# A change to a kernel

A Trainium2 kernel in raw Bass. Each change is traced through the code before it is run; then its result is given, and at the end why.

## The inputs

From the reference program:

~~~python
kernel_name = 'mk_metaformer_d1_conv_nchw256_r4_6d8907'
~~~

The reference program's inputs, by name, type and shape:

~~~text
x: float32 [32, 64, 56, 56]
L0_conv_move1_bias: float32 [64]
L0_conv_w3: float32 [64, 64, 3, 3]
L0_conv_bn1_gamma: float32 [64]
L0_conv_bn1_beta: float32 [64]
L0_conv_bn1_mean: float32 [64]
L0_conv_bn1_var: float32 [64]
L0_conv_prelu1_move: float32 [64]
L0_conv_prelu1_slope: float32 [64]
L0_conv_prelu1_bias: float32 [64]
L0_conv_move2_bias: float32 [64]
L0_conv_w_pw: float32 [64, 64, 1, 1]
L0_conv_bn2_gamma: float32 [64]
L0_conv_bn2_beta: float32 [64]
L0_conv_bn2_mean: float32 [64]
L0_conv_bn2_var: float32 [64]
L0_conv_prelu2_move: float32 [64]
L0_conv_prelu2_slope: float32 [64]
L0_conv_prelu2_bias: float32 [64]
L0_ffn_gate_w: float32 [64, 8]
L0_ffn_gate_b: float32 [8]
L0_ffn_w1: float32 [8, 64, 256]
L0_ffn_b1: float32 [8, 256]
L0_ffn_w2: float32 [8, 256, 64]
L0_ffn_b2: float32 [8, 64]
~~~

## The kernel

This version passes the check below. Parts that the changes do not touch are left out, as marked.

~~~python
import concourse.bass as bass
from concourse import mybir
from contextlib import ExitStack
def metaformer_kernel(nc, x, move1, w3, g1, be1, mu1, va1, pm1, ps1, pb1, move2, w_pw,
                      g2, be2, mu2, va2, pm2, ps2, pb2, gate_w, gate_b, w1, b1, w2, b2, out):
    fp32, bf16 = mybir.dt.float32, mybir.dt.bfloat16
    i32, u32 = mybir.dt.int32, mybir.dt.uint32
    ALU, ACT, AX = mybir.AluOpType, mybir.ActivationFunctionType, mybir.AxisListType
    ds = bass.ds
    IMAGES, C, H, W = x.shape
    E, _, F = w1.shape
    HW = H * W
    PAIRS = IMAGES // 2
    P = 2 * C
    TOKENS = IMAGES * HW
    CAPACITY = -(-5 * TOKENS // (4 * E))
    CHUNK_ROWS = 8
    NCH = H // CHUNK_ROWS
    CW = CHUNK_ROWS * W
    TILES = -(-HW // P)
    LAST = HW - (TILES - 1) * P
    SLOTS = 2 * TILES
    assert 2 * LAST == P
    GROUP = 4
    RGROUP = 3
    NG = -(-TILES // RGROUP)
    ME = 2 * E
    GW = P + 2 * E
    HP, WP = H + 2, W + 2
    TAPS = 9
    XBUF, ZBUF = 4, 3
    GATE, TOKEN, KIND = C, C + 1, C + 2
    UNIT = C + 3
    PLACE = 4
    WIDE = 3 * C
    SUPER = 256
    SUB = SUPER // P
    TP = TOKENS // 2
    GROUPS = E * (E + 1) // 2
    group_at = [e * (2 * E + 1 - e) // 2 for e in range(E + 1)]
    NSUP = (TP + GROUPS * (SUPER - 1)) // SUPER
    BLOCKS0 = (HW + GROUPS * (SUPER - 1)) // SUPER
    BLOCKS1 = -(-HW // SUPER)
    BLOCKS = BLOCKS0 + BLOCKS1 * (PAIRS - 1)
    PACK = 1 << (HW + SUPER).bit_length()
    MID = 128
    assert NSUP - MID <= 256 and PACK * NSUP < 1 << 24
    HC = F // C
    KT = F // P
    WCOLS = F + 2 * KT * C + 2 * KT + 1
    W2_AT, B1_AT, B2_AT = F, F + 2 * KT * C, F + 2 * KT * C + 2 * KT
    RING = 8
    STRIDE = 12
    LOAD_AT, STORE_AFTER, ADD_AT, LAG = 63, 19, 62, 13
    GROUPS_AT = (5, 6, 7, 8, 9, 10, 11)
    SIDE = 2 * STRIDE
    ROUNDS = 7
# ... lines 58 to 60 left out
    PIECES = (13, 12)
    assert sum(PIECES) == TILES and PIECES[0] * GROUPS + GROUPS <= 512
    FILL_ROW, OPEN_ROW = 32, 64
    KROWS = OPEN_ROW + 1
    piece_at = [sum(PIECES[:q]) for q in range(len(PIECES))]
    NPIECE = len(PIECES)
    EPS_C, EPS_T, EPS_BN = 1e-6, 1e-5, 1e-5
    LIMIT = 10000.0
    last_chunk = [min(((min((g + 1) * RGROUP * P, HW)) - 1) // CW, NCH - 1) for g in range(NG)]
    group_tiles = [list(range(g * RGROUP, min((g + 1) * RGROUP, TILES))) for g in range(NG)]
    assert group_tiles[-1] == [TILES - 1]
    scatters = [len(tiles) for tiles in group_tiles]
    group_slot = [min(c + 2, NCH + 1) for c in last_chunk]
    NROWS = BLOCKS * SUPER
    SPARE = RING * SUB * P + 1
    rows = nc.dram_tensor("pairs_by_group", (PLACE * (NROWS + 1), UNIT), fp32).ap()
    row_pairs = rows[PLACE:, :].rearrange("(r u) w -> r (u w)", u=PLACE)[:, 0:2 * UNIT]
    done = nc.dram_tensor("results_by_pair", (PLACE * (SPARE + TP), C), fp32).ap()
    done_pairs = done[PLACE * SPARE:, :].rearrange("(t u) c -> t (u c)", u=PLACE)[:, 0:P]
    wtab = nc.dram_tensor("weights_by_group", (GROUPS, P, WCOLS), fp32).ap()
    x2d = nc.dram_tensor("block_output", (PAIRS, P, HW), fp32).ap()
    x_v = x.rearrange("(n i) c h w -> n (i c) (h w)", i=2)
    out_v = out.rearrange("(n i) c h w -> n (i c) (h w)", i=2)
    PJ = 28
    PP = HW // PJ
# ... lines 86 to 88 left out
    with ctx:
        def sb(name, shape, dt=fp32):
            return ctx.enter_context(nc.sbuf_tensor(name, shape, dt))
        def sem(name):
            return ctx.enter_context(nc.semaphore(name))
        taken = {}
        def part_of(t, p, *shape):
            n = 1
            for d in shape:
                n *= d
            at = taken.get(t.name, 0)
            taken[t.name] = at + n
            names = "abc"[:len(shape)]
            dims = {k: d for k, d in zip(names, shape)}
            return t[0:p, at:at + n].rearrange(f"p ({' '.join(names)}) -> p {' '.join(names)}", **dims)
        X = sb("X", [P, XBUF * HW])
        Z = sb("Z", [P, ZBUF * HW])
        S1 = sb("S1", [P, 2, HP, WP], bf16)
        X2 = sb("X2", [P, TILES * P])
        ROWS = sb("ROWS", [P, 2, TILES, 3 * UNIT])
        SQ = sb("SQ", [P, 2, CW])
        N1S = sb("N1", [P, 2 * CW])
        N2S = sb("N2", [P, 2 * CW])
        N1, N2 = (t[:].rearrange("p (k w) -> p k w", k=2) for t in (N1S, N2S))
        S2 = sb("S2", [P, 2, CW], bf16)
        VAR1 = sb("VAR1", [2 * NCH, CW])
        RA1 = sb("RA1", [2 * NCH, CW])
        RB1 = sb("RB1", [2 * NCH, CW])
        RSTD1 = sb("RSTD1", [2 * NCH, CW])
        SSQ = sb("SSQ", [P, 2, SLOTS])
        SQR = sb("SQR", [P, 2, RGROUP, P])
        LOGS = sb("LOGS", [P, 2, SLOTS, E])
        var2, r0, ra, rb, rst = (sb(n, [P, SLOTS]) for n in ("var2", "r0", "ra", "rb", "rst"))
        mx, imin, ssum, prob, posn = (
            sb(n, [P, SLOTS]) for n in ("mx", "imin", "ssum", "prob", "posn"))
        rowid, newid, part, own, smaller, larger, swapped, group = (
            sb(n, [P, TILES]) for n in ("rowid", "newid", "part", "own", "smaller", "larger", "swapped", "group"))
        rowi, parti, owni = (sb(n, [P, TILES], i32) for n in ("rowi", "parti", "owni"))
        onegroup = sb("onegroup", [P, TILES, GROUPS], bf16)
        rowsel2 = sb("rowsel2", [P, PIECES[0], GROUPS])
        onenew = sb("onenew", [P, TILES, GROUPS], bf16)
        tile_tot2 = sb("tile_tot2", [KROWS, GROUPS], bf16)
        fill, opened, grown, upto, jump, every = (
            sb(n, [P, GROUPS]) for n in ("fill", "opened", "grown", "upto", "jump", "every"))
        addi = sb("addi", [P, GROUPS], i32)
        newb = sb("newb", [P, GROUPS], bf16)
        used = sb("used", [P, 1])
        logit = sb("logit", [P, SLOTS, E])
        shifted = sb("shifted", [P, SLOTS, E])
        expo = sb("expo", [P, SLOTS, E])
        cand = logit
        rowsel = sb("rowsel", [P, SLOTS, E])
        onehot = sb("onehot", [P, SLOTS, E], bf16)
        tile_tot = sb("tile_tot", [SLOTS, E], bf16)
        idx = sb("idx", [P, 2, TILES], u32)
        base = sb("base", [P, E])
# ... lines 145 to 159 left out
        WB = sb("WB", [P, TAPS + 1, P], bf16)
        W3 = part_of(X2, P, C * TAPS)
        ABSW = part_of(X2, P, C * TAPS)
        SW = part_of(X2, P, TAPS + 1, P)
        WPW = sb("WPW", [P, C])
        ABSP = sb("ABSP", [P, C])
        PARAMS = ("va1", "va2", "g1", "g2", "be1", "be2", "mu1", "mu2",
                  "pm1", "pm2", "pb1", "pb2", "ps1", "ps2", "move1", "move2")
        NPAR = len(PARAMS)
        PROWS = NPAR + E * HC + E
        prow = sb("prow", [PROWS, P])
        par = sb("par", [P, PROWS])
        cst = sb("cst", [P, 32])
        biasrow = sb("biasrow", [KROWS, RGROUP, GW], bf16)
        RT = part_of(X, P, RING, SUB, 2 * UNIT)
        RTH = RT.rearrange("p r j (h w) -> p r j h w", h=2)
        XT = part_of(X, P, 2, SUPER)
        HB = part_of(X, P, 2, HC, SUPER)
        WR = part_of(X, P, RING, WCOLS)
        YS = part_of(X, P, 2, SUPER)
        Y2 = part_of(N1S, P, SUB, P)
        SGN = part_of(N1S, P, SUB, P)
        PAIRNO = sb("PAIRNO", [P, RING, SUB], u32)
        SPARES = sb("SPARES", [P, RING, SUB])
        FINITE = part_of(N1S, P, SUB, P).bitcast(i32)
        RES = part_of(X, P, RING, SUB, WIDE)
        PAD = sb("PAD", [P, 2, UNIT])
        BB = sb("BB", [P, GROUPS, 2 * KT + 1])
        RX = ROWS[:].rearrange("p a k r -> p (a k r)")
        kinds = part_of(N2S, 1, NSUP)
        bank = [ctx.enter_context(nc.psum_tensor(f"bank{n}", [P, 512], fp32)) for n in range(8)]
        CEN, VARP, CONV, PW, SPREAD, PRE = bank[0], bank[1], bank[2:4], bank[4], bank[5], bank[7]
        second = [g > 0 and group_slot[g] == group_slot[g - 1] for g in range(NG)]
        ROWP = [PRE if second[g] else bank[6] for g in range(NG)]
        TOT0, SUM0 = SLOTS * E, SLOTS * E + E
        TOT2, SUM2 = SUM0 + E, PIECES[0] * GROUPS
        s_param = sem("param_loaded")
        s_gate = sem("gate_loaded")
        s_w = sem("conv_weights_loaded")
        s_fill = sem("constants_filled")
        s_zero = sem("zeroed")
        s_absw = sem("abs_weights")
        s_sgn = sem("sign_weights")
        s_setp = sem("setup_products")
        s_setstep = sem("setup_step")
        s_setsd = sem("setup_sqrt")
        s_const = sem("channel_constants")
        s_x = [sem("x_even_loaded"), sem("x_odd_loaded")]
        s_cen = sem("centered")
        s_xc = sem("centered_copied")
        s_sq = sem("squared")
        s_vp = sem("variance_partial")
        s_v1 = sem("variance_read")
        s_sd1 = sem("rstd_guess_ready")
        s_nw = sem("newton_step")
        s_r1 = sem("rstd_ready")
        s_bc = sem("rstd_spread")
        s_xn = sem("normalized")
        s_s1 = sem("sign1_ready")
        s_cv = sem("conv_done")
        s_z1 = sem("sum1_ready")
        s_n1 = sem("negative1_ready")
        s_q1 = sem("prelu1_ready")
        s_s2 = sem("sign2_ready")
        s_pw = sem("pointwise_done")
        s_z2 = sem("sum2_ready")
        s_n2 = sem("negative2_ready")
        s_q2 = sem("prelu2_ready")
        s_gw = sem("gate_weights_ready")
        s_br = sem("bias_row_ready")
        s_x2 = sem("block_ready")
        s_tr = sem("rows_transposed")
        s_st = sem("row_stats_ready")
        s_lr = sem("logits_read")
        s_route = sem("route_step")
        s_rv = sem("row_variance")
        s_rs = sem("row_std")
        s_sh = sem("logits_shifted")
        s_ex = sem("exponentials")
        s_oh = sem("onehot_ready")
        s_tt = sem("tile_totals")
        s_of = sem("tile_offsets")
        s_pf = sem("prefix_ready")
        s_og = sem("group_onehot_ready")
        s_ng = sem("new_blocks_ready")
        s_nb = sem("new_blocks_selected")
        s_t2 = sem("group_tile_totals")
        s_t2c = sem("group_totals_copied")
        s_pq = sem("group_prefix_ready")
        s_pv = sem("group_prefix_read")
        s_x2s = [sem(f"block_stored_{j}") for j in range(NCH)]
        s_rr = sem("rows_routed")
        s_sl = sem("rows_scaled")
        s_rw = sem("rows_widened")
        s_sc = [[sem(f"scattered_{'even' if k == 0 else 'odd'}_{g}") for g in range(NG)] for k in range(2)]
        s_pad = sem("blocks_cleared")
        s_rt = [sem(f"super_rows_loaded_{k}") for k in range(RING)]
        s_bb = sem("expert_biases_ready")
        s_wtab = sem("weights_by_group_written")
# ... lines 259 to 278 left out
        FILLS = 26
        GATE_AT = 3 * P
        VAR_STEP = 3
        ROUTE_AT = (0, 0, 5, 7, 8, 11, 12, 14, 14, 14, 15, 17, 17, 18, 24, 24, 27, 31)
        SLICES = 5
        NROUTE = ROUTE_AT[-1]
        GSTEPS = 4
        def wait(eng, s, count):
            if isinstance(count, int) and count <= 0:
                return
            eng.wait_ge(s, count)
        def wait_apart(eng, s, count):
            wait(eng, s, count)
            if not isinstance(count, int):
                eng.sem_inc(s_past, 1)
        def super_tiles(eng, first, end, one):
            passes = (end - first) // RING
            if passes:
                with eng.Fori(0, passes) as n:
                    for u in range(RING):
                        one(n * RING + (first + u), (first + u) % RING)
            for k in range(first + passes * RING, end):
                one(k, k % RING)
        class Pair:
            def __init__(self, n, odd):
                self.n, self.odd = n, odd
            def x(self, c=0, width=HW):
                return ds((self.n % XBUF) * HW + c, width)
            def z(self, c=0, width=CW):
                return ds((self.n % ZBUF) * HW + c, width)
        def software_pipeline(eng, stage, constants=None):
            def run(i, odd):
                pick = lambda k: Pair(i + k, (odd + k) % 2)
                static = isinstance(i, int)
                ok = lambda k: not static or 0 <= i + k < PAIRS
                stage(*(pick(k) if ok(k) else None for k in (2, 1, 0, -1, -2)))
# ... lines 315 to 324 left out
        def hidden(q):
            return (bank[2][:, 0:SUPER], bank[3][:, 0:SUPER], bank[2][:, SUPER:2 * SUPER], bank[4][:, 0:SUPER])[q]
        def image_bank(odd, g):
            return bank[1] if (odd + g) % 2 == 0 else bank[6]
        def units(p):
            return ROWS[:, p.odd].rearrange("p k (u w) -> p k u w", w=UNIT)
        def T3(odd):
            w = PJ * P
            return Z[0:PP, odd * w:odd * w + w]
        def centered(c, alone):
            return SPREAD if alone and c % 2 else CEN
        WTAB_DMAS = E * (2 + 2 * KT) + 1
        INV, BIAS, ABSM, S_, OMS, OM1, NB1P = 0, 2, 4, 6, 8, 9, 11
        B1P, CA, SG2, B2P, NB2P, CB, TS, TA, TBB = 10, 12, 13, 14, 15, 16, 18, 20, 22
        col = lambda k, n=1: cst[:, k:k + n]
        prm = lambda name, n=1: par[:, PARAMS.index(name):PARAMS.index(name) + n]
        @block.gpsimd
        def _(pool):
            n = [0]
            def step(ins):
                n[0] += 1
                ins.then_inc(s_fill, 1)
            def fence():
                pool.wait_ge(s_fill, n[0])
# ... lines 349 to 400 left out
            def vector_clear(c, rou, old):
                if old and c == 0:
                    wait_apart(pool, s_rr, old.n + 1)
                if rou and c == 2:
                    wait_apart(pool, s_sh, rou.n + 1)
                if rou and c in (3, 5, 6):
                    wait_apart(pool, s_route, rou.n * NROUTE + ROUTE_AT[{3: 5, 5: 11, 6: 14}[c]])
                if rou and c == 4:
                    wait_apart(pool, s_sl, rou.n * SLICES + SLICES - 1)
            def add_block(p, j):
                wait_apart(pool, s_q2, p.n * NCH + j + 1)
                wait_apart(pool, s_x2s[j], p.n * 16)
                old = next(g for g in range(NG) if last_chunk[g] >= j and (g + 1) * RGROUP * P >= (j + 1) * CW
                           or g == NG - 1)
                wait(pool, s_tr, (p.n - 1) * NG + old + 1)
                pool.tensor_tensor(X2[:, j * CW:(j + 1) * CW], Z[:, p.z(j * CW)], X[:, p.x(j * CW, CW)],
                                   ALU.add).then_inc(s_x2, 1)
            def scatter_tiles(p, first, end):
                for k in range(first, end):
                    m = P if k < TILES - 1 else LAST
                    pool.indirect_dma_start(
                        rows, bass.IndirectOffsetOnAxis(ap=idx[0:m, p.odd, k:k + 1], axis=0),
                        ROWS[0:m, p.odd, k, :], None).then_inc(s_sc[p.odd][k // RGROUP], 16)
            def one_pass(con, rou, sca):
                for c in range(NCH):
                    late, j = (con, c - 1) if c else (rou, NCH - 1)
                    if sca and c:
                        if c == 1:
                            wait_apart(pool, s_rr, sca.n + 1)
                            wait_apart(pool, s_rw, sca.n + 1)
                            wait_apart(pool, s_pad, sca.n * 16 + 16)
                        scatter_tiles(sca, (c - 1) * TILES // (NCH - 1), c * TILES // (NCH - 1))
                    if late:
                        vector_clear(c, rou, sca)
                        add_block(late, j)
            def run(i, odd):
                pick = lambda k: Pair(i + k, (odd + k) % 2) if not isinstance(i, int) or 0 <= i + k < PAIRS else None
                one_pass(pick(0), pick(-1), pick(-2))
# ... lines 439 to 445 left out
            def scatter_super(k, u):
                wait_apart(pool, s_wide, k + 1)
                for j in range(SUB):
                    pool.indirect_dma_start(
                        done, bass.IndirectOffsetOnAxis(ap=PAIRNO[:, u, j:j + 1], axis=0),
                        RES[:, u, j, :], None,
                    ).then_inc(s_back[u], 16)
            super_tiles(pool, 0, NSUP, scatter_super)
        @block.sync
        def _(sp):
            def load(p):
                sp.dma_start(X[:, p.x()], x_v[ds(p.n, 1)].rearrange("a p m -> (a p) m")).then_inc(s_x[p.odd], 16)
# ... lines 458 to 467 left out
            def load_block(q, odd):
                if isinstance(q, int) and q == 0:
                    for j in range(NCH):
                        sp.wait_ge(s_x2s[j], 16 * PAIRS)
                sp.dma_start(RX[:, odd * HW:odd * HW + HW], x2d[ds(q, 1)].rearrange("a p m -> (a p) m")).then_inc(s_rx[odd], 16)
# ... lines 473 to 476 left out
            def clear_blocks(n):
                at, m = (n * BLOCKS1 + BLOCKS0 - BLOCKS1, BLOCKS1) if n else (0, BLOCKS0)
                wait(sp, s_pad, n * 16)
                sp.dma_start(row_pairs[at * SUPER:(at + m) * SUPER, :].rearrange("(b p) c -> p b c", p=P),
                             PAD[:].rearrange("p j c -> p (j c)").unsqueeze(1).to_broadcast([P, m * SUB, 2 * UNIT])
                             ).then_inc(s_pad, 16)
            def store_block(n, j):
                c = slice(j * CW, (j + 1) * CW)
                wait(sp, s_x2, n * NCH + j + 1)
                sp.dma_start(x2d[n, :, c], X2[:, c]).then_inc(s_x2s[j], 16)
            def group_weights(e):
                g, m = slice(group_at[e], group_at[e + 1]), E - e
                sp.dma_start(wtab[g, 0:C, 0:F], w1[e:e + 1].to_broadcast([m, C, F])).then_inc(s_wtab, 16)
                sp.dma_start(wtab[g, C:P, 0:F], w1[e:E]).then_inc(s_wtab, 16)
                for t in range(KT):
                    rest = w2[e:E, t * P:(t + 1) * P, :]
                    for h, part in ((0, rest[0:1].to_broadcast([m, P, C])), (1, rest)):
                        at = W2_AT + (h * KT + t) * C
                        sp.dma_start(wtab[g, :, at:at + C], part).then_inc(s_wtab, 16)
# ... lines 496 to 510 left out
            for k in range(2):
                for g in range(NG):
                    sp.wait_ge(s_sc[k][g], 16 * scatters[g] * (PAIRS // 2))
            first_rows = row_pairs[0:NSUP * SUPER, :].rearrange("(b r) c -> r c b", r=SUPER)
            sp.dma_start(kinds[:, :], first_rows[0, KIND:KIND + 1, :], allow_slow_non_contiguous=True).then_inc(s_kind, 16)
            def load_rows(k, u):
                sp.dma_start(RT[:, u], row_pairs[ds(k * SUPER, SUPER), :].rearrange("(p j) c -> p j c", j=SUB)).then_inc(s_rt[u], 16)
            def load_weights(k, u):
                group = sp.value_load(kinds[0:1, ds(k, 1)].bitcast(i32), min_val=0, max_val=GROUPS - 1)
                sp.dma_start(WR[:, u], wtab[ds(group, 1)].rearrange("a p w -> (a p) w")).then_inc(s_rt[u], 16)
            def super_tile(k, u):
                wait_apart(sp, s_res, k - RING + 1)
                load_rows(k, u)
                load_weights(k, u)
            def results_back(q, odd):
                last = LOAD_AT - LAG + odd * STRIDE
                for u in range(RING):
                    wait_apart(sp, s_back[u], (q - odd) * (SIDE * 16 * SUB // RING // 2) + ((last - u) // RING + 1) * (16 * SUB))
# ... lines 529 to 536 left out
            def load3(q, odd):
                results_back(q, odd)
                wait(sp, s_c3, NG3 * (q - 1))
                sp.dma_start(T3(odd).rearrange("p (j c) -> p j c", c=P), done_v[ds(q, 1)].rearrange("a p j c -> (a p) j c")).then_inc(s_in3[odd], 16)
            def reload(q, odd):
                wait(sp, s_out[odd], (q - odd) * 8)
                load_block(q, odd)
            def store3(q, odd):
                wait(sp, s_c3, NG3 * (q + 1))
                sp.dma_start(out_v[ds(q, 1)].rearrange("a p m -> (a p) m"),
                             RX[:, odd * HW:odd * HW + HW]).then_inc(s_out[odd], 16)
            def two_pairs(i, first=False):
                for r in range(SIDE):
                    k = LOAD_AT + r
                    super_tile(i * SIDE + k, k % RING)
                    for odd in range(2):
                        if r == odd * STRIDE:
                            load3(i * 2 + odd, odd)
                            if not first:
                                reload(i * 2 + odd, odd)
                        if (r - STORE_AFTER - odd * STRIDE) % SIDE == 0 and not (first and r < STORE_AFTER):
                            store3(i * 2 + odd if r >= STORE_AFTER + odd * STRIDE else i * 2 + odd - 2, odd)
# ... lines 559 to 567 left out
            for u in range(RING):
                sp.wait_ge(s_back[u], 16 * SUB * len(range(u, NSUP, RING)))
            load3(q + 1, 1)
            reload(q + 1, 1)
# ... lines 572 to 576 left out
        def _(pe):
            mm = nc.tensor.matmul
            pe.wait_ge(s_fill, FILLS)
            def parameters():
                pe.wait_ge(s_setstep, 1)
                nc.tensor.transpose(PRE[0:P, 0:PROWS], prow[:, :], ident[0:PROWS, 0:PROWS]).then_inc(s_setp, 1)
            def sign_weights():
                pe.wait_ge(s_gate, 48)
                mm(PW[:, GATE_AT:GATE_AT + E], center[:, :], gw2[:, :], start=True, stop=True)
                pe.wait_ge(s_sgn, 4)
                for t0 in range(0, TAPS + 1, GROUP):
                    bk = (CONV[0], CONV[1], PW)[t0 // GROUP]
                    for t in range(t0, min(t0 + GROUP, TAPS + 1)):
                        last = nc.tensor.transpose(bk[:, (t - t0) * P:(t - t0 + 1) * P], SW[:, t, :], ident[:, :])
                    last.then_inc(s_setp, 1)
            def bias_row():
                pe.wait_ge(s_gw, 1)
                mm(PRE[0:KROWS, 0:GW], col(CB).to_broadcast([P, KROWS]), row_weights[:, :],
                   start=True, stop=True).then_inc(s_setp, 1)
            def center_chunk(cen, c, alone):
                wait(pe, s_sq, cen.n * NCH + c - alone)
                mm(centered(c, alone)[:, 0:CW], center[:, :], X[:, cen.x(c * CW, CW)],
                   start=True, stop=True).then_inc(s_cen, 1)
                if alone and c == 3:
                    parameters()
                if alone and c == 4:
                    sign_weights()
                if alone and c == NCH - 1:
                    bias_row()
# ... lines 606 to 618 left out
            def one_pass(cen, nor, con, rou, old):
                alone = not (nor or con)
                for c in range(NCH):
# ... lines 622 to 647 left out
                    if for_rows:
                        for g in range(NG):
                            if group_slot[g] != rows_slot:
                                continue
                            wait(pe, s_x2, for_rows.n * NCH + last_chunk[g] + 1)
                            before = [b for b in range(g) if second[b] == second[g]]
                            if second[g] and not before:
                                wait(pe, s_pv, for_rows.n * NPIECE)
                            else:
                                wait(pe, s_st, for_rows.n * NG + (before[-1] + 1 if before else 0))
                            if g == 0 and isinstance(for_rows.n, int) and for_rows.n == 0:
                                pe.wait_ge(s_br, 1)
                            m = len(group_tiles[g])
                            mm(ROWP[g][:, 0:m * GW], ones[0:KROWS, :], biasrow[:, 0:m, :].rearrange("p k w -> p (k w)"),
                               start=True, stop=False)
                            for k in group_tiles[g]:
                                at = k % RGROUP * GW
                                last = mm(ROWP[g][:, at:at + GW], X2[:, k * P:(k + 1) * P],
                                          row_weights[:, :], start=False, stop=k == group_tiles[g][-1])
                            last.then_inc(s_tr, 1)
                    if rou and c == 5:
# ... lines 669 to 699 left out
            PT, YT, YB = bank[0], bank[5], bank[7]
# ... lines 701 to 739 left out
            def image_group(q, odd, g):
                if g == 0:
                    wait(pe, s_in3[odd], (q - odd) * 8 + 16)
                wait(pe, s_c3, q * NG3 + g - 1)
                for j in range(GROUP):
                    t = (g * GROUP + j) * P
                    last = nc.tensor.transpose(image_bank(odd, g)[:, j * PP:(j + 1) * PP], T3(odd)[:, t:t + P], ident[0:PP, 0:PP])
                last.then_inc(s_t3, 1)
            super_pass(2, 2)
            super_tiles(pe, 3, ADD_AT, super_pass)
            def two_pairs(i):
                for r in range(SIDE):
                    k = ADD_AT + r
                    super_pass(i * SIDE + k, k % RING)
                    if r % STRIDE in GROUPS_AT:
                        image_group(i * 2 + r // STRIDE, r // STRIDE, GROUPS_AT.index(r % STRIDE))
            two_pairs(0)
            with pe.Fori(0, ROUNDS - 1) as i_n:
# ... lines 758 to 767 left out
        def _(act):
            A = nc.scalar.activation
# ... lines 770 to 780 left out
            def one_pass(cen, nor, con, rou, old):
                for c in range(NCH):
# ... lines 783 to 788 left out
                    if cen:
                        act.wait_ge(s_cen, cen.n * NCH + c + 1)
                        wait_apart(act, s_x2, (cen.n - ZBUF) * NCH + c + 1)
                        src = centered(c, not (nor or con))[:, 0:CW]
                        A(Z[:, cen.z(c * CW)], src, ACT.Copy).then_inc(s_xc, 1)
                        wait(act, s_vp, cen.n * NCH + c - 1)
                        A(SQ[:, (cen.odd + c) % 2, :], src, ACT.Square).then_inc(s_sq, 1)
                        if not (nor or con) and c == 2:
                            act.wait_ge(s_setstep, VAR_STEP)
                            A(col(TS, 2), col(TA, 2), ACT.Abs_reciprocal_sqrt).then_inc(s_setsd, 1)
                    if nor and c == 0:
                        wait_apart(act, s_sd1, nor.n + 1)
                        A(RB1[:, :], RA1[:, :], ACT.Square).then_inc(s_nw, 1)
                    if con:
                        wait_apart(act, s_z1, con.n * NCH + c + 1)
# ... lines 804 to 816 left out
                    if rou and c == 2:
                        act.wait_ge(s_rv, rou.n + 1)
                        A(r0[:, :], var2[:, :], ACT.Abs_reciprocal_sqrt).then_inc(s_rs, 1)
                    if rou and c == 3:
                        act.wait_ge(s_sh, rou.n + 1)
                        A(expo[:], shifted[:], ACT.Exp).then_inc(s_ex, 1)
                    if rou and c == 6:
                        wait(act, s_sl, (rou.n + 1) * SLICES)
                        A(units(rou)[:, :, 2, 0:C], units(rou)[:, :, 0, 0:C], ACT.Copy).then_inc(s_rw, 1)
                    if for_rows:
                        r, odd = for_rows.n, for_rows.odd
                        for g in range(NG):
                            if group_slot[g] != rows_slot:
                                continue
                            wait(act, s_tr, r * NG + g + 1)
                            n = len(group_tiles[g])
                            src = ROWP[g][:, 0:n * GW].rearrange("p (k w) -> p k w", w=GW)
                            if g == 0:
                                wait_apart(act, s_lr, r - 1)
                            A(LOGS[:, odd].rearrange("p (h k) e -> p k h e", h=2)[:, g * RGROUP:g * RGROUP + n],
                              src[:, :, P:GW].rearrange("p k (h e) -> p k h e", h=2), ACT.Copy)
                            wait(act, s_sc[odd][g], (r - odd) * 8 * scatters[g])
                            A(units(for_rows)[:, g * RGROUP:g * RGROUP + n, 0:2, 0:C],
                              src[:, :, 0:P].rearrange("p k (h c) -> p k h c", h=2), ACT.Copy)
                            wait(act, s_st, r * NG + g - 1)
                            for i in range(n):
                                for h in range(2):
                                    k = h * TILES + group_tiles[g][i]
                                    m = P if k % TILES < TILES - 1 else LAST
                                    last = A(SQR[0:m, (odd * NG + g) % 2, i, h * C:h * C + C], src[0:m, i, h * C:h * C + C], ACT.Square,
                                             accum_out=SSQ[0:m, odd, k:k + 1])
                            last.then_inc(s_st, 1)
            software_pipeline(act, one_pass, s_const)
            PT, YT = bank[0], bank[5]
            def super_pass(k, ring, t=True, h=True, y=True, wide=True):
                if t:
                    b = (ring + 1) % 2
                    wait(act, s_pt, k + 2)
                    wait(act, s_h, HC * k)
                    A(XT[:, b, :], PT[:, 0:SUPER], ACT.Copy).then_inc(s_xt, 1)
                if h:
                    wait(act, s_y, k - 1)
                    for q in (1, 0, 2):
                        wait(act, s_h, HC * k + (2 if q == 1 else HC - 1))
                        at = B1_AT + q % 2 * KT + q // 2
                        last = A(HB[:, ring % 2, q, :], hidden(q), ACT.Relu, bias=WR[:, ring, at:at + 1])
                    last.then_inc(s_ha, 1)
                if wide:
                    u = (ring - 3) % RING
                    wait_apart(act, s_res, k - 2)
                    A(RES[:, u, :, P:WIDE], RES[:, u, :, 0:C], ACT.Copy).then_inc(s_wide, 1)
# ... lines 868 to 883 left out
        def _(dve):
            V = nc.vector
            n = [0]
            def step(ins):
                n[0] += 1
                ins.then_inc(s_setstep, 1)
                dve.wait_ge(s_setstep, n[0])
# ... lines 891 to 905 left out
            dve.wait_ge(s_absw, 2)
            step(V.tensor_reduce(col(ABSM), ABSW[:, :], AX.X, ALU.add))
            step(V.tensor_reduce(col(ABSM + 1), ABSP[:, :], AX.X, ALU.add))
            step(V.tensor_scalar(col(ABSM), col(ABSM), 1.0 / (C * TAPS), None, ALU.mult))
            step(V.tensor_scalar(col(ABSM + 1), col(ABSM + 1), 1.0 / C, None, ALU.mult))
# ... lines 911 to 935 left out
            for t0 in range(0, TAPS + 1, GROUP):
                t1 = min(t0 + GROUP, TAPS + 1)
                bk = (CONV[0], CONV[1], PW)[t0 // GROUP]
                step(V.tensor_copy(WB[:, t0:t1, :], bk[:, 0:(t1 - t0) * P].rearrange("p (t m) -> p t m", m=P)))
            V.memset(SSQ[:], 1.0).then_inc(s_const, 1)
            def part16(t):
                return t[0:KROWS].rearrange("p a b -> p (a b)")[:, 0:GW]
            high, middle = part16(onehot), part16(onenew)
            rest, low = part16(rowsel), part16(cand)
            dve.wait_ge(s_setp, 5)
            step(V.memset(biasrow[:], 0.0))
            step(V.tensor_copy(high, PRE[0:KROWS, 0:GW]))
            step(V.tensor_tensor(rest, PRE[0:KROWS, 0:GW], high, ALU.subtract))
            step(V.tensor_copy(middle, rest))
            step(V.tensor_tensor(low, rest, middle, ALU.subtract))
            for r, piece in ((0, high), (FILL_ROW, middle), (OPEN_ROW, low)):
                step(V.tensor_copy(biasrow[r:r + 1], piece[r:r + 1].unsqueeze(1).to_broadcast([1, RGROUP, GW])))
            dve.sem_inc(s_br, 1)
            over = lambda ap, m: ap.unsqueeze(1).to_broadcast([P, SLOTS, m])
            spread = lambda ap: ap.unsqueeze(2).to_broadcast([P, SLOTS, E])
            images = lambda ap: ap.rearrange("p (h k) -> p k h", h=2)
            def route(p, c):
                r = [ROUTE_AT[c]]
                def op(ins, s=None):
                    if s is not None:
                        ins.then_inc(s, 1)
                        return
                    r[0] += 1
                    ins.then_inc(s_route, 1)
                    wait(dve, s_route, p.n * NROUTE + r[0])
                if c == 0:
                    dve.wait_ge(s_st, (p.n + 1) * NG)
                    op(V.tensor_scalar(var2[:], SSQ[:, p.odd], 1.0 / C, EPS_T, ALU.mult, ALU.add), s_rv)
                if c == 1:
                    dve.wait_ge(s_rs, p.n + 1)
                    op(V.tensor_tensor(ra[:], r0[:], r0[:], ALU.mult))
                    op(V.scalar_tensor_tensor(out=rb[:], in0=ra[:], scalar=-0.5, in1=var2[:], op0=ALU.mult, op1=ALU.mult))
                    op(V.scalar_tensor_tensor(out=rst[:], in0=rb[:], scalar=1.5, in1=r0[:], op0=ALU.add, op1=ALU.mult))
                    V.tensor_tensor(logit[:], LOGS[:, p.odd], spread(rst[:]), ALU.mult).then_inc(s_lr, 1)
                    dve.wait_ge(s_lr, p.n + 1)
                    op(V.tensor_tensor(logit[:], logit[:], over(gb[:, :], E), ALU.add))
                    op(V.tensor_reduce(mx[:], logit[:], AX.X, ALU.max))
                    op(V.tensor_tensor(shifted[:], logit[:], spread(mx[:]), ALU.subtract), s_sh)
                if c == 2:
                    dve.wait_ge(s_sh, p.n + 1)
                    op(V.scalar_tensor_tensor(out=cand[:], in0=shifted[:], scalar=0.0, in1=over(iota8[:, :], E),
                                              op0=ALU.is_ge, op1=ALU.mult))
                    op(V.tensor_reduce(imin[:], cand[:], AX.X, ALU.min))
                if c == 3:
                    op(V.tensor_tensor(onehot[:], over(iota8[:, :], E), spread(imin[:]), ALU.is_equal))
                    V.memset(onehot[LAST:P, TILES - 1, :], 0.0)
                    op(V.memset(onehot[LAST:P, SLOTS - 1, :], 0.0), s_oh)
                if c == 4:
                    V.tensor_tensor(smaller[:], imin[:, 0:TILES], imin[:, TILES:SLOTS], ALU.min)
                    V.tensor_tensor(swapped[:], imin[:, 0:TILES], imin[:, TILES:SLOTS], ALU.is_gt)
                    op(V.tensor_tensor(larger[:], imin[:, 0:TILES], imin[:, TILES:SLOTS], ALU.max))
                    op(V.scalar_tensor_tensor(out=group[:], in0=smaller[:], scalar=1.0, in1=smaller[:], op0=ALU.add, op1=ALU.mult))
                    op(V.scalar_tensor_tensor(out=group[:], in0=group[:], scalar=-0.5, in1=larger[:], op0=ALU.mult, op1=ALU.add))
# ... lines 994 to 997 left out
                if c == 6:
                    dve.wait_ge(s_ex, p.n + 1)
                    op(V.tensor_reduce(ssum[:], expo[:], AX.X, ALU.add))
                    op(V.reciprocal(prob[:], ssum[:]))
                if c == 7:
# ... lines 1003 to 1017 left out
                if c == 10:
                    op(V.tensor_tensor(rowsel[:], rowsel[:], onehot[:], ALU.mult))
                    op(V.tensor_reduce(posn[:], rowsel[:], AX.X, ALU.add))
                def piece(q):
                    n, k = PIECES[q], slice(piece_at[q], piece_at[q] + PIECES[q])
                    dve.wait_ge(s_pq, p.n * NPIECE + q + 1)
                    op(V.tensor_tensor(rowsel2[:, 0:n, :], PRE[:, 0:n * GROUPS].rearrange("p (k g) -> p k g", g=GROUPS),
                                       onegroup[:, k, :], ALU.mult), s_pv)
                def piece_rows(q):
                    n, k = PIECES[q], slice(piece_at[q], piece_at[q] + PIECES[q])
                    dve.wait_ge(s_pv, p.n * NPIECE + q + 1)
                    op(V.tensor_reduce(rowid[:, k], rowsel2[:, 0:n, :], AX.X, ALU.add))
                if c == 11:
                    dve.wait_ge(s_pq, p.n * NPIECE + 1)
# ... lines 1032 to 1058 left out
                    V.scalar_tensor_tensor(out=units(p)[:, :, 2, GATE], in0=posn[:, 0:TILES], scalar=float(CAPACITY),
                                           in1=prob[:, 0:TILES], op0=ALU.is_lt, op1=ALU.mult)
                if c == 15:
                    op(V.tensor_scalar(rowi[:], rowid[:], float(PACK * MID), None, ALU.add))
                    V.tensor_scalar(owni[:], rowi[:], PACK.bit_length() - 1, None, ALU.arith_shift_right)
                    op(V.tensor_scalar(parti[:], rowi[:], PACK - 1, None, ALU.bitwise_and))
                    dve.wait_ge(s_nb, p.n + 1)
                    op(V.tensor_reduce(newid[:], onenew[:], AX.X, ALU.add))
                if c == 16:
                    op(V.scalar_tensor_tensor(out=newid[:], in0=newid[:], scalar=float(MID - 1), in1=owni[:],
                                              op0=ALU.add, op1=ALU.subtract))
                    op(V.scalar_tensor_tensor(out=newid[:], in0=parti[:], scalar=float(SUPER + 1), in1=newid[:],
                                              op0=ALU.is_ge, op1=ALU.mult))
                    op(V.tensor_tensor(own[:], owni[:], newid[:], ALU.add))
                    op(V.scalar_tensor_tensor(out=part[:], in0=own[:], scalar=float(SUPER), in1=parti[:],
                                              op0=ALU.mult, op1=ALU.add))
                    V.scalar_tensor_tensor(out=idx[:, p.odd, :], in0=part[:], scalar=float(PLACE), in1=swapped[:],
                                           op0=ALU.mult, op1=ALU.subtract).then_inc(s_rr, 1)
                assert r[0] == ROUTE_AT[c + 1]
            def scale_rows(p, i):
                k = slice(i * TILES // SLICES, (i + 1) * TILES // SLICES)
                n = k.stop - k.start
                both = units(p)[:, k, 0:2, 0:C]
                V.tensor_tensor(both, both, images(rst[:])[:, k].unsqueeze(3).to_broadcast([P, n, 2, C]),
                                ALU.mult).then_inc(s_sl, 1)
            def one_pass(cen, nor, con, rou, old):
                for c in range(NCH):
                    late, j = (con, c - 1) if c else (rou, NCH - 1)
                    norm, jn = (nor, c - 1) if c else (con, NCH - 1)
                    first = nor and c == 0
                    if first:
                        wait(dve, s_vp, (nor.n + 1) * NCH)
                        V.tensor_scalar(VAR1[:, :], VARP[0:2 * NCH, 0:CW], EPS_C, None, ALU.add).then_inc(s_v1, 1)
                    if con:
                        dve.wait_ge(s_cv, con.n * NCH + c + 1)
                        z = Z[:, con.z(c * CW)]
                        V.scalar_tensor_tensor(out=z, in0=CONV[(con.odd + c) % 2][:, 0:CW], scalar=col(S_), in1=z,
                                               op0=ALU.mult, op1=ALU.add).then_inc(s_z1, 1)
                    if norm:
                        dve.wait_ge(s_bc, norm.n * NCH + jn + 1)
                        dve.wait_ge(s_xc, norm.n * NCH + jn + 1)
                        z = Z[:, norm.z(jn * CW)]
                        V.tensor_tensor(z, z, SPREAD[:, 0:CW], ALU.mult).then_inc(s_xn, 1)
                    if old and c == 0:
                        route(old, 14)
                    if rou and c >= 2:
                        route(rou, {2: 0, 3: 2, 4: 5, 5: 8, 6: 11}[c])
                    if rou and c == 5:
                        scale_rows(rou, 4)
                    if first:
                        wait(dve, s_nw, nor.n * 2 + 1)
                        V.tensor_tensor(RB1[:, :], RB1[:, :], VAR1[:, :], ALU.mult).then_inc(s_nw, 1)
                    if late:
                        dve.wait_ge(s_pw, late.n * NCH + j + 1)
                        z = Z[:, late.z(j * CW)]
                        V.scalar_tensor_tensor(out=z, in0=PW[:, 0:CW], scalar=col(S_ + 1), in1=z,
                                               op0=ALU.mult, op1=ALU.add).then_inc(s_z2, 1)
                    if con:
                        dve.wait_ge(s_n1, con.n * NCH + c + 1)
                        z = Z[:, con.z(c * CW)]
                        V.scalar_tensor_tensor(out=z, in0=N1[:, c % 2, :], scalar=col(OM1), in1=z,
                                               op0=ALU.mult, op1=ALU.add).then_inc(s_q1, 1)
                    if first:
                        wait(dve, s_nw, nor.n * 2 + 2)
                        wait(dve, s_bc, nor.n * NCH)
                        V.scalar_tensor_tensor(out=RSTD1[:, :], in0=RB1[:, :], scalar=-3.0, in1=RA1[:, :],
                                               op0=ALU.add, op1=ALU.mult).then_inc(s_r1, 1)
                    if old and c == 0:
                        route(old, 15)
# ... lines 1128 to 1147 left out
            YB = bank[7]
# ... lines 1149 to 1159 left out
                    def gstep(ins, wait=wait):
                        g[0] += 1
                        ins.then_inc(s_g, 1)
                        wait(dve, s_g, (k - 2) * GSTEPS + g[0])
# ... lines 1164 to 1176 left out
            def add_group(q, odd, g):
                if g == 0:
                    wait_apart(dve, s_rx[odd], (q - odd) * 8 + 16)
                wait(dve, s_t3, q * NG3 + g + 1)
                part = RX[:, odd * HW:odd * HW + HW].rearrange("p (t j) -> p j t", j=PJ)[:, g * GROUP:(g + 1) * GROUP, :]
                V.scalar_tensor_tensor(out=part, in0=image_bank(odd, g)[:, 0:GROUP * PP].rearrange("p (j t) -> p j t", t=PP),
                                       scalar=col(CB), in1=part, op0=ALU.add, op1=ALU.add).then_inc(s_c3, 1)
# ... lines 1184 to 1187 left out
            with dve.Fori(0, ROUNDS) as i_n:
                for r in range(SIDE):
                    k = ADD_AT + r
                    super_pass(i_n * SIDE + k, k % RING)
                    if r % STRIDE in GROUPS_AT:
                        add_group(i_n * 2 + r // STRIDE, r // STRIDE, GROUPS_AT.index(r % STRIDE))
            for k in range(ADD_AT + ROUNDS * SIDE, NSUP + 2):
                super_pass(k, k % RING, h=k < NSUP)
# ... lines 1196 to 1198 left out
_INS = ['x', 'L0_conv_move1_bias', 'L0_conv_w3', 'L0_conv_bn1_gamma', 'L0_conv_bn1_beta', 'L0_conv_bn1_mean',
# ... lines 1200 to 1203 left out
def kernel(**inputs):
# ... lines 1205 to 1210 left out
    for name in _INS:
        a = _np.ascontiguousarray(inputs[name])
        arrays[f"in_{name}_dram"] = a
        args.append(nc.dram_tensor(f"in_{name}_dram", a.shape, _mybir.dt.from_np(a.dtype), kind="ExternalInput").ap())
    shape = inputs['x'].shape
    args.append(nc.dram_tensor("out_0_dram", shape, _mybir.dt.float32, kind="ExternalOutput").ap())
# ... lines 1217 to 1220 left out
~~~

## The check

Each version is built for the chip and then run in the instruction-level simulator with its race detector on. The run must end, and the outputs must be finite and agree with the reference within bounds. A version can fail by a data race, a semaphore race, a deadlock, NaN or inf, wrong values, a read of memory that it has not written, or a refusal by the build. The simulator fills memory that was never written with NaN and refuses most reads of bytes that still belong to an earlier tile. The race detector takes semaphore waits and drains, with what follows from them, as order. Queue order serves between TensorE's matmuls and transposes, except in the row-tile case below; on another engine it does not order a compute instruction's write after an earlier compute instruction's read, whatever the distance. It also counts as data races, when nothing orders them, two engines on one PSUM bank and 32-partition quadrant, reads included; two matmuls from different row tiles of one tiling mode into one bank and quadrant; and two Pool instructions in which different Q7 cores both read or both write the same 16 partitions, the cores being counted from each operand's start partition. A wait on an engine's compute instruction covers its earlier compute instructions. Most reads of SBUF or PSUM bytes last written under another tensor's name are refused, padding included.

## Change 1, to the kernel above

~~~diff
--- before.py
+++ after.py
@@ -116,7 +116,8 @@
         RB1 = sb("RB1", [2 * NCH, CW])
         RSTD1 = sb("RSTD1", [2 * NCH, CW])
         SSQ = sb("SSQ", [P, 2, SLOTS])
-        SQR = sb("SQR", [P, 2, RGROUP, P])
+        SQR = sb("SQR", [P, 2, RGROUP, P], bf16)
+        SQW = sb("SQW", [P, 2, RGROUP, P])
         LOGS = sb("LOGS", [P, 2, SLOTS, E])
         var2, r0, ra, rb, rst = (sb(n, [P, SLOTS]) for n in ("var2", "r0", "ra", "rb", "rst"))
         mx, imin, ssum, prob, posn = (
@@ -189,6 +190,7 @@
         kinds = part_of(N2S, 1, NSUP)
         bank = [ctx.enter_context(nc.psum_tensor(f"bank{n}", [P, 512], fp32)) for n in range(8)]
         CEN, VARP, CONV, PW, SPREAD, PRE = bank[0], bank[1], bank[2:4], bank[4], bank[5], bank[7]
+        WIDE_FROM = group_slot.index(NCH)
         second = [g > 0 and group_slot[g] == group_slot[g - 1] for g in range(NG)]
         ROWP = [PRE if second[g] else bank[6] for g in range(NG)]
         TOT0, SUM0 = SLOTS * E, SLOTS * E + E
@@ -230,6 +232,7 @@
         s_x2 = sem("block_ready")
         s_tr = sem("rows_transposed")
         s_st = sem("row_stats_ready")
+        s_ss = sem("row_squares_summed")
         s_lr = sem("logits_read")
         s_route = sem("route_step")
         s_rv = sem("row_variance")
@@ -839,6 +842,10 @@
                             A(units(for_rows)[:, g * RGROUP:g * RGROUP + n, 0:2, 0:C],
                               src[:, :, 0:P].rearrange("p k (h c) -> p k h c", h=2), ACT.Copy)
                             wait(act, s_st, r * NG + g - 1)
+                            if g >= WIDE_FROM:
+                                wait(act, s_ss, r * (NG - WIDE_FROM) + g - WIDE_FROM - 1)
+                                A(SQW[:, (g - WIDE_FROM) % 2, 0:n, :], src[:, :, 0:P], ACT.Square).then_inc(s_st, 1)
+                                continue
                             for i in range(n):
                                 for h in range(2):
                                     k = h * TILES + group_tiles[g][i]
@@ -965,6 +972,7 @@
                     wait(dve, s_route, p.n * NROUTE + r[0])
                 if c == 0:
                     dve.wait_ge(s_st, (p.n + 1) * NG)
+                    dve.wait_ge(s_ss, (p.n + 1) * (NG - WIDE_FROM))
                     op(V.tensor_scalar(var2[:], SSQ[:, p.odd], 1.0 / C, EPS_T, ALU.mult, ALU.add), s_rv)
                 if c == 1:
                     dve.wait_ge(s_rs, p.n + 1)
@@ -1081,6 +1089,12 @@
                 both = units(p)[:, k, 0:2, 0:C]
                 V.tensor_tensor(both, both, images(rst[:])[:, k].unsqueeze(3).to_broadcast([P, n, 2, C]),
                                 ALU.mult).then_inc(s_sl, 1)
+            def row_squares(p, g):
+                n, k = len(group_tiles[g]), group_tiles[g][0]
+                dve.wait_ge(s_st, p.n * NG + g + 1)
+                V.tensor_reduce(SSQ[:, p.odd].rearrange("p (h k) -> p k h", h=2)[:, k:k + n],
+                                SQW[:, (g - WIDE_FROM) % 2, 0:n].rearrange("p k (h c) -> p k h c", h=2),
+                                AX.X, ALU.add).then_inc(s_ss, 1)
             def one_pass(cen, nor, con, rou, old):
                 for c in range(NCH):
                     late, j = (con, c - 1) if c else (rou, NCH - 1)
@@ -1099,6 +1113,10 @@
                         dve.wait_ge(s_xc, norm.n * NCH + jn + 1)
                         z = Z[:, norm.z(jn * CW)]
                         V.tensor_tensor(z, z, SPREAD[:, 0:CW], ALU.mult).then_inc(s_xn, 1)
+                    if rou and c in (1, 2):
+                        for g in range(WIDE_FROM, NG):
+                            if group_slot[g] == c - 1 + NCH:
+                                row_squares(rou, g)
                     if old and c == 0:
                         route(old, 14)
                     if rou and c >= 2:
~~~

### Trace

1. The hunks in order:
 - `SQR` becomes bf16, and a new fp32 `SQW` `[P, 2, RGROUP, P]` is allocated.
 - `WIDE_FROM = group_slot.index(NCH)` is added.
 - A new semaphore `s_ss` is added.
 - ACT: for `g >= WIDE_FROM` one Square goes from bank 6 or 7 into `SQW`, increments `s_st` and then hits `continue`.
 - DVE `route` c == 0: an extra wait on `s_ss`.
 - DVE: new `row_squares(p, g)` reduces `SQW` into `SSQ` and increments `s_ss`.
 - DVE `one_pass`: calls at c = 1 and c = 2 when `rou` exists.

2. Numbers. C = 64 (256 channels does not fit P = 128 lanes, and `2 * LAST == P` with `PIECES = (13, 12)` gives TILES = 25, LAST = 64 at P = 128), so HW = 24·128 + 64 = 3136, H = W = 56, NCH = 7, CW = 448. RGROUP = 3 gives NG = 9. `last_chunk`: 383, 767, 1151, 1535, 1919, 2303, 2687, 3071, 3135 divided by 448 give 0, 1, 2, 3, 4, 5, 5, 6, 6. `group_slot` is 2, 3, 4, 5, 6, 7, 7, 8, 8. `WIDE_FROM` is therefore 5, four wide groups exist (5 to 8), and `second` is true for 6 and 8. E = 8 fits `PIECES[0] * GROUPS + GROUPS <= 512` (GROUPS = 36), so GW = 144.

3. Do the DVE calls pick the right groups? `group_slot[g] == c - 1 + NCH`: c = 1 selects slot 7 (g = 5, 6), c = 2 selects slot 8 (g = 7, 8). Each wide group is reduced once per pair, four `s_ss` increments per pair. The lines that set `rows_slot` in `one_pass` are left out. Slots 7 and 8 exceed the last c of 6, so they fall at c = 0 and c = 1 of the following pass, where that pair is `rou`; the DVE calls come one slot later.

4. Is an `SQW` half overwritten before DVE has read it? Halves: g5 → 0, g6 → 1, g7 → 0, g8 → 1. ACT waits `s_ss >= 4r + g - 6`. For r = 0: g5 −1 and g6 0 (skipped), g7 1, g8 2. g7 replaces g5, whose reduce is increment 1; g8 replaces g6, increment 2. For r = 3: g5 needs 11, which is g7 of pair 2 (8 + 3); g6 needs 12, which is g8 of pair 2. For the last pair the same arithmetic holds. Every write after a read is ordered by a semaphore exactly.

5. Does DVE read `SQW` only after the Square? `dve.wait_ge(s_st, p.n * NG + g + 1)`. ACT alone increments `s_st` on the printed lines, once per group in order, the wide branch included. For r = 0, g5 waits for 6, which is the Square of g5. The narrow groups still increment on `last`, so no count is lost by the `continue`.

6. Does the new cycle ACT → DVE → ACT close on itself? At c = 1 ACT g7 waits for `s_ss` 4r + 1. DVE reaches `row_squares` at c = 1 after z1 of chunk 1 and the normalisation of `nor` chunk 0. ACT itself has already passed `wait_apart(act, s_z1, con.n * NCH + c + 1)` in that slot, so z1 is no obstacle. The normalisation needs `s_bc` of chunk 0, from PE, after `s_r1`, which DVE issued at c = 0. It also needs `s_xc`, from an earlier pass. `row_squares(g5, g6)` then waits for ACT's work of c = 0.

7. ACT's c = 0 work waits for `s_tr` of g5 and g6. PE's g5 and g6 need `s_x2` chunk 5, added at the end of the preceding pass. g6 has no earlier second group, so it waits for `s_pv` of previous pairs. None of these needs DVE work after its c = 1 call. PE's g7 wants `s_st >= 9r + 6` and g8 wants 9r + 7, both given by ACT at c = 0. The rest of PE's `one_pass` is left out, but no printed line there waits on a later DVE step. At c = 2 the old code already made DVE wait for `(p.n + 1) * NG` at the same place, so g7 and g8 add no new dependency. The drain pass, with only `rou` and `old`, has fewer waits still.

8. Are PSUM reads still released late enough? In the wide branch ACT performs the `LOGS` copy, the `units` copy and the Square, all of bank 6 or 7, and the increment sits on the Square, the last of them. A wait on it covers the earlier ones. DVE touches only SBUF here, so no new bank pair appears.

9. Is `SSQ` ordered? ACT writes tiles 0–14 of both halves, DVE tiles 15–24, so their columns are disjoint. The var2 read follows `s_st` 9(n+1) and the new `s_ss` 4(n+1), so DVE's own writes are awaited. Against the read by pair r − 2 on the same `odd`: DVE later waited for `s_rs`, which ACT raised after `s_rv`, so that read is complete. The initial memset increments `s_const`, which ACT's pipeline is given; DVE's first reduce waits on ACT's `s_st` and so comes after it. The part of `software_pipeline` that waits for `s_const` is left out.

10. Are the operands legal and mapped correctly? The reduce input is `[P, n, 2, 64]`, reduced over the last axis to `[P, n, 2]`. The output is `SSQ[:, odd]` viewed `p k h`, columns h·25 + tile, which is the old `k = h * TILES + tile`. All are fp32 in SBUF, so the sum is not low precision. The Square reads `[P, n, 128]` with row step 144 and writes `[P, n, 128]`. `p.odd` and the `SQW` half are Python integers.

11. The last tile: g8 now squares all 128 partitions, where `m = LAST` limited it to 64, so `SSQ` rows 64–127 no longer stay 1.0. Can that make NaN? Those rows come from `X2` columns 3136–3199, which the matmul already read, and whose results the `LOGS` and `units` copies already took on all partitions. Columns of that pad are beyond W3, ABSW and SW (2432 columns) and beyond `add_block` (3136). A finite sum of squares is at least 0, and `EPS_T` 1e-5 keeps var2 positive, so the root is at most about 316. The rows are kept out by the two `onehot` memsets, and the scatter uses `0:m` with 64. The pad's filler is on a left-out line; its finiteness is already needed by the logits.

12. Does bf16 `SQR` spoil the narrow sums? The Trainium skill's page on activation tables states that the accumulator output adds the fp32 results. `accum_out` is still fp32 `SSQ`, and no printed line reads `SQR`. So its rounding does not reach the variance.

13. Space: `SQR` falls from 3072 to 1536 bytes and `SQW` adds 3072, a net growth of 1536 per partition. With F taken as 256 the printed tensors come to about 204,000 bytes before and 205,500 after, against about 208 KiB by the SBUF page. Lines 145 to 159 (identity, ones, masks) are left out, so the total cannot be formed; about 7.4 KB remains for them.

14. Weighing: no ordering fault was found, and the counts close for the first, middle and last pairs. The riskiest new access is ACT's Square of g7 over the half holding g5, closed by `wait(act, s_ss, r * (NG - WIDE_FROM) + g - WIDE_FROM - 1)`. The residual risk is the unseen space sum, then the unseen slot order in `one_pass`. The forecast is a pass.

Verdict before the run: it passes the check (chance of passing: 77 in 100).

### Result

The version passed the check. It also gave the right result on a Trainium2 chip.

## Why change 1 passed

A near version failed with a data race:

~~~text
RaceCondition: Single-core race (core 0)
WRITE(SQW) without proper synchronization with prior op READ(SQW) which is DVE instruction #1678, but this WRITE is only synchronized with DVE instructions through #1677.
Prior Instruction I-12201 : DVE TensorReduce wait:S[row_stats_ready]>=141 out=[dt.float32@SSQ_set+65:[[100, 128], [1, 3], [25, 2]]] in=[dt.float32@SQW_set:[[768, 128], [64, 6], [1, 64]]] op=AluOpType.add axis=AxisListType.X  update:S[row_squares_summed]++1
[cut]
~~~

From that version to this one:

~~~diff
--- before.py
+++ after.py
@@ -844,5 +844,5 @@
                             wait(act, s_st, r * NG + g - 1)
                             if g >= WIDE_FROM:
-                                wait(act, s_ss, (r - 1) * (NG - WIDE_FROM) + g - WIDE_FROM)
+                                wait(act, s_ss, r * (NG - WIDE_FROM) + g - WIDE_FROM - 1)
                                 A(SQW[:, (g - WIDE_FROM) % 2, 0:n, :], src[:, :, 0:P], ACT.Square).then_inc(s_st, 1)
                                 continue
@@ -1101,8 +1101,4 @@
                     norm, jn = (nor, c - 1) if c else (con, NCH - 1)
                     first = nor and c == 0
-                    if rou and c in (1, 2):
-                        for g in range(WIDE_FROM, NG):
-                            if group_slot[g] == c - 1 + NCH:
-                                row_squares(rou, g)
                     if first:
                         wait(dve, s_vp, (nor.n + 1) * NCH)
@@ -1118,4 +1114,8 @@
                         z = Z[:, norm.z(jn * CW)]
                         V.tensor_tensor(z, z, SPREAD[:, 0:CW], ALU.mult).then_inc(s_xn, 1)
+                    if rou and c in (1, 2):
+                        for g in range(WIDE_FROM, NG):
+                            if group_slot[g] == c - 1 + NCH:
+                                row_squares(rou, g)
                     if old and c == 0:
                         route(old, 14)
~~~

Most fragile is the two-half `SQW` ring: g5 and g7 share half 0, g6 and g8 half 1. ACT may overwrite a half only after DVE's reduce of the group two before it. Four reduces run per pair, so g of pair r must wait for increment 4r + g - 6, which is `r * (NG - WIDE_FROM) + g - WIDE_FROM - 1`.

The near version waited for `(r - 1) * (NG - WIDE_FROM) + g - WIDE_FROM`, that is 4r + g - 9, three increments too few. Its message names a DVE reduce with `row_stats_ready>=141` = 15·9 + 5 + 1, so pair 15, g = 5. `SSQ_set+65` agrees (50 + 15), and the read starts at offset 0 of `SQW`. The overwriting instruction is not named; it is likely g7 of pair 15. The old line asked it for 58, the g6 reduce of pair 14, whereas g5 of pair 15 gives 61, and the new line asks for exactly 61.

The deciding rule comes from the message, and the Trainium skill's overview agrees: engines are independent, so an ACT write after a DVE read needs a semaphore that covers that read. The opposite direction is held by `dve.wait_ge(s_st, p.n * NG + g + 1)`.

The trace in hindsight. The forecast was right. Step 4 decided it: its counts recompute (pair 0: −1, 0, 1, 2; pair 3: 11 for g5, 12 for g6), and the same formula gives 61 for g7 of pair 15. The printed space total also recounts, to 204,008 bytes before and 205,544 after.

Step 7 rested partly on PE's left-out `one_pass` lines, step 9 on the left-out `s_const` wait, step 11 on the pad's unseen filler and on group masking that may sit in left-out route lines, and step 13 on unseen tensors. The pass settles these for the simulator: no deadlock, no NaN, and the space suffices. The correct result on the chip was reported separately.

To carry over. When work moves to another engine through a two-half buffer, write out which increment marks the read of the half about to be overwritten, within one pair and across pairs, and compare it with the wait's number.
